# A change to a kernel

A Trainium2 kernel in raw Bass. Each change is traced through the code before it is run; then its result is given, and at the end why.

## The inputs

From the reference program:

~~~python
kernel_name = 'mk_perceiver_d1_seqx_r4_e643f4'
~~~

The reference program's inputs, by name, type and shape:

~~~text
x: float32 [32, 64, 256]
ctx_1024: float32 [32, 1601, 256]
_lenS2: int32 [32]
L0_xattn_Wk: float32 [256, 256]
L0_xattn_bk: float32 [256]
L0_xattn_Wq: float32 [256, 256]
L0_xattn_bq: float32 [256]
L0_xattn_Wv: float32 [256, 256]
L0_xattn_bv: float32 [256]
L0_attn_W_w: float32 [768, 256]
L0_attn_W_b: float32 [768]
L0_attn_proj_w: float32 [256, 256]
L0_attn_proj_b: float32 [256]
L0_attn_ln_g: float32 [256]
L0_attn_ln_b: float32 [256]
L0_attn_rpb: float32 [1023, 16]
L0_ffn_w_gate: float32 [768, 256]
L0_ffn_w_up: float32 [768, 256]
L0_ffn_w_down: float32 [256, 768]
~~~

## The kernel

This version passes the check below. Parts that the changes do not touch are left out, as marked.

~~~python
from contextlib import ExitStack
import numpy as np
import concourse.bass as bass
from concourse import mybir
ALU = mybir.AluOpType
ACT = mybir.ActivationFunctionType
AX = mybir.AxisListType
F32 = mybir.dt.float32
F16 = mybir.dt.float16
I32 = mybir.dt.int32
P = 128
B, SQ, D, H = 32, 64, 256, 16
DH = D // H
LK = 1601
KT = D // P
ROWS = B * SQ
TILES = ROWS // P
PAIRS = H // 2
NT = -(-LK // P)
LAST = LK - (NT - 1) * P
CH = 512
HALF = 2 * CH
NCH = -(-LK // CH)
W_SCALE = 256.0
MASK = 32768.0
ROW_M, ROW_MASK, KROWS = 96, 104, 105
Q_SCALE = 0.25 / W_SCALE
LN_EPS = 1e-5
ROUND = 12582912.0
VW = DH + 1
def chunk(c):
    return c * CH, min((c + 1) * CH, LK)
C_ID, C_HM, C_DM, C_IQ, C_HQ = 0, 128, 130, 138, 202
C_ALL = C_HQ + 2
# ... lines 35 to 45 left out
SCHEDULE = [
# ... lines 47 to 62 left out
UNITS = [x for x in SCHEDULE if x[0] in ("K", "V", "MX", "MT", "OT")]
PER = {k: sum(x[0] == k for x in SCHEDULE) for k in ("K", "V", "MX", "MT", "OT", "ST", "PV", "CH", "QS")}
RING = 3
OSTEPS = 5
A_MX = 16
def k_part(i):
    if i < 6:
        return slice(i % 2, i % 2 + 1), *chunk(i // 2)
    return slice(0, KT), *chunk(3)
def k_written(n, i):
    return (PER["K"] + 1) * n + (i + 1 if i < 6 else 8)
def mx_part(i):
    if i < A_MX:
        return i // 4, [(i // 4 + 4 * (i % 4 // 2), 0)], i % 2
# ... lines 77 to 84 stand in the diff
    dve.wait_ge(step, first + 2)
    dve.tensor_tensor(t, t, ve, ALU.mult).then_inc(step, 1)
    dve.wait_ge(step, first + 3)
    dve.tensor_scalar(t, t, -0.5, 1.5, ALU.mult, ALU.add).then_inc(step, 1)
    dve.wait_ge(step, first + 4)
    dve.tensor_tensor(r, r, t, ALU.mult).then_inc(step, 1)
    dve.wait_ge(step, first + 5)
def cross_attention(nc, sb, ctx, dram):
    def alloc(name, shape, dt):
        return ctx.enter_context(nc.sbuf_tensor(name, shape, dt))
    def psum(name, shape):
        return ctx.enter_context(nc.psum_tensor(name, shape, F32))
    def sem(name):
        return ctx.enter_context(nc.semaphore(name))
# ... lines 99 to 104 stand in the diff
    WV_HI = alloc("WV_HI", [P, KT, D], F16)
    WV_LO = alloc("WV_LO", [P, KT, D], F16)
    BQ = alloc("BQ", [P, KT], F32)
    BK = alloc("BK", [P, KT], F32)
    BV = alloc("BV", [P, D], F32)
    LENI = alloc("LENI", [P, B], I32)
    LEN = alloc("LEN", [P, B], F32)
    LENP = alloc("LENP", [B, 1], F32)
    LENPI = alloc("LENPI", [B, 1], I32)
# ... lines 114 to 119 left out
    STK_MEM = [alloc(f"STK{u}", [P, PAIRS * LK], F16) for u in range(2)]
    STK = [mem[:, :].rearrange("p (j t) -> p j t", j=PAIRS) for mem in STK_MEM]
    V = [alloc(f"V{u}", [P, NT, H, VW], F32) for u in range(2)]
    PR = alloc("PR", [P, 2, H * SQ], F32)
    QSTK = alloc("QSTK", [P, PAIRS, ROWS], F16)
    QS = alloc("QS", [P, 2, PAIRS, 2, SQ], F16)
    MXP = alloc("MXP", [P, PAIRS, NCH], F32)
    MCOL = alloc("MCOL", [P, P], F32)
# ... lines 128 to 131 left out
    O_PS = psum("O_PS", [P, 512])
    W_PS = [psum(f"W_PS{i}", [P, 512]) for i in range(RING)]
    V1 = V[1][:, :, :, :].rearrange("p t h v -> p (t h v)")
    TOKI = V1[0:B, 0:LK]
    KMH = V1[0:B, LK + 1:2 * LK + 1].bitcast(F16)[:, 0:LK]
    QMR = V1[32:33, 0:ROWS // 2].bitcast(F16)
# ... lines 138 to 157 stand in the diff
    stk_a = [sem(f"stk_a{c}") for c in range(4)]
    stk_b = [sem(f"stk_b{c}") for c in range(4)]
    v_ps, v_sb = sem("v_ps"), sem("v_sb")
    qs_ready = sem("qs_ready")
# ... lines 162 to 185 stand in the diff
                break
        if kind == "K":
            need(eng, k_32, k_written(at + 2, i))
        elif kind == "V":
            need(eng, v_sb, PER["V"] * (at + 1) + i + 1)
        elif kind == "MX":
            need(eng, mx_done, PER["MX"] * (at + 1) + i + 1)
        elif kind == "MT":
# ... lines 194 to 220 stand in the diff
        def load(n):
            need(sp, ctx_lo, 2 * n)
            for k in range(KT):
                sp.dma_start(CTX[:, k, :], dram["ctx_t"][bass.ds(n, 1), k * P:(k + 1) * P, :].rearrange("a p t -> p (a t)"))\
                    .then_inc(in_ctx, 16)
        def stack(n, u, half):
            lo, hi = (0, HALF) if half == 0 else (HALF, LK)
            done = stk_a if half == 0 else stk_b
            if half == 0:
                need(sp, s_ps, NT * (n - 1))
            sp.wait_ge(k_lo, PER["K"] * n + (4 if half == 0 else 7))
            if half == 0:
                sp.dma_start(STK[u][ROW_MASK:ROW_MASK + 1, :, :],
                             dram["kmask"][bass.ds(n, 1), :].rearrange("a (o t) -> a o t", o=1).broadcast_to([1, PAIRS, LK]))\
                    .then_inc(stk_m, 16)
            for c in range(4):
                rows = slice(32 * c, 32 * c + 32)
                for q, part in enumerate((K_HI, K_LO, K_HI)):
                    sp.dma_start(STK[u][32 * q:32 * q + 32, c::4, lo:hi], part[rows, :, lo:hi]).then_inc(done[c], 16)
        def query_stack(lo, hi, done):
            for c in range(4):
# ... lines 242 to 281 stand in the diff
            k32 = K32[:, i % 4, 0:size].rearrange("p (m t) -> p m t", t=hi - lo)
            pool.wait_ge(k_32, k_written(n, i))
            if i == 0:
                for c in range(4):
                    need(pool, stk_a[c], 48 * n)
            elif i == 4:
                for c in range(4):
                    need(pool, stk_b[c], 48 * n)
            zero = MCOL[:, 0:1].unsqueeze(2).broadcast_to([P, m.stop - m.start, hi - lo])
            pool.tensor_tensor(K_HI[:, m, lo:hi], k32, zero, ALU.add).then_inc(k_hi, 1)
            pool.wait_ge(k_hi, PER["K"] * n + i + 1)
            pool.tensor_tensor(K_LO[:, m, lo:hi], k32, K_HI[:, m, lo:hi], ALU.subtract).then_inc(k_lo, 1)
        def ctx_low(n, u, half):
            lo, hi = (0, HALF) if half == 0 else (HALF, LK)
# ... lines 296 to 328 stand in the diff
                    free_bank(pe, b, pos)
                    bank = W_PS[pos % RING]
                if kind == "ST":
                    par = (u + i) % 2
                    if i == 0:
                        pe.wait_ge(m_rows, b + 1)
                    need(pe, p_sb, NT * b + i - 1)
                    m = P if i < NT - 1 else LAST
                    for j in range(PAIRS):
                        last = pe.matmul(S_PS[par][0:m, j * 2 * SQ:(j + 1) * 2 * SQ],
                                         STK[u][0:KROWS, j, i * P:i * P + m], QS[0:KROWS, u, j, :, :],
                                         start=True, stop=True)
                    last.then_inc(s_ps, 1)
                elif kind == "PV":
                    par = (u + i) % 2
                    m = P if i < NT - 1 else LAST
# ... lines 345 to 350 stand in the diff
                        last = pe.matmul(O_PS[r:r + VW, (h // 4) * SQ:(h // 4 + 1) * SQ],
                                         V[u][0:m, i, h, :], PR[0:m, par, h * SQ:(h + 1) * SQ],
                                         start=(i == 0 and h < 4), stop=(i == NT - 1), skip_group_check=True)
                    last.then_inc(pv_done, 1)
                elif kind == "K":
                    n = b + 2
                    ms, lo, hi = k_part(i)
# ... lines 358 to 364 left out
                elif kind == "V":
                    for s in range(2 if i < 6 else 1):
                        t = 2 * i + s
                        lo, hi = t * P, min((t + 1) * P, LK)
# ... lines 369 to 371 left out
                                             start=(e == 0), stop=(e == 5), skip_group_check=True)
                    last.then_inc(v_ps, 1)
                elif kind == "MX":
                    n = b + 1
                    c, todo, at = mx_part(i)
                    lo, hi = chunk(at)
# ... lines 378 to 385 stand in the diff
                        pe.wait_ge(stk_b[c], 48 * (n + 1))
                    for j, s in todo:
                        last = pe.matmul(bank[:, s * LAST:s * LAST + hi - lo], QS[0:KROWS, w, j, :, :],
                                         STK[w][0:KROWS, j, lo:hi], start=True, stop=True, skip_group_check=True)
                    last.then_inc(mx_ps, 1)
                elif kind == "MT":
                    pe.wait_ge(m_col, b + 2)
                    pe.transpose(bank[:, 0:P], MCOL[:, :], CST[:, C_ID:C_ID + P]).then_inc(m_ps, 1)
# ... lines 394 to 398 left out
        def turn(r):
            for t in range(4 * r, 4 * r + 4):
                pe.wait_ge(xn_ready, t + 1)
                if t % 2 == 0 and t >= 4:
                    pe.wait_ge(xt_lo, t // 2 - 1)
                for k in range(KT):
                    last = pe.transpose(XT_BANK[t // 2 % 2][:, (2 * k + t % 2) * P:(2 * k + t % 2 + 1) * P],
                                        XN[:, t % 4, k * P:(k + 1) * P], CST[:, C_ID:C_ID + P])
                last.then_inc(xt_ps, 1)
# ... lines 408 to 435 stand in the diff
            last = pe.transpose(W_PS[0][0:SQ, g4 * P:(g4 + 1) * P], OSB[:, g4, :], CST[:, C_ID:C_ID + P])
# ... lines 437 to 460 stand in the diff
                    m = P if i < NT - 1 else LAST
                    act.wait_ge(s_ps, NT * b + i + 1)
                    need(act, pv_done, NT * b + i - 1)
                    nc.scalar.activation(PR[0:m, par, :], S_PS[par][0:m, :], ACT.Exp).then_inc(p_sb, 1)
                elif kind == "K":
                    n = b + 2
                    ms, lo, hi = k_part(i)
                    act.wait_ge(k_ps, PER["K"] * n + i + 1)
                    need(act, k_lo, PER["K"] * n + i - 3)
                    for s, m in enumerate(range(ms.start, ms.stop)):
                        cols = slice(s * LAST, s * LAST + hi - lo)
                        nc.scalar.activation(K32[:, i % 4, cols], bank[:, cols], ACT.Identity,
                                             bias=BK[:, m:m + 1], scale=1 / W_SCALE).then_inc(k_32, 1)
                elif kind == "V":
                    n = b + 1
                    act.wait_ge(v_ps, PER["V"] * n + i + 1)
                    need(act, pv_done, NT * (n - 1))
                    t0, t1, m = (2 * i, 2 * i + 2, P) if i < 6 else (12, 13, LAST)
# ... lines 479 to 518 stand in the diff
            need(dve, v_ps, PER["V"] * (n - 1))
            dve.tensor_copy(CTX_HI[:, u, :, lo:hi], CTX[:, :, lo:hi]).then_inc(ctx_hi, 1)
        def query_stack(n, w):
            need(dve, s_ps, NT * (n - 1))
            for a in range(2):
                dve.tensor_scalar(QS[0:KROWS, w, :, a, :], QSTK[0:KROWS, :, bass.ds(n * SQ, SQ)],
                                  CST[0:KROWS, C_HQ + a:C_HQ + a + 1], None, ALU.mult).then_inc(qs_ready, 1)
        def part_max(n, i, bank):
            dve.wait_ge(mx_ps, PER["MX"] * n + i + 1)
            if i == 0:
                need(dve, m_col, n)
            if i < 24:
                _, todo, at = mx_part(i)
                j = todo[0][0]
                dve.tensor_reduce(MXP[:, j, at:at + 1], bank[:, :], AX.X, ALU.max).then_inc(mx_done, 1)
            else:
                g4 = 4 * (i - 24)
                dve.tensor_reduce(MXP[:, g4:g4 + 4, 3], bank[:, 0:4 * LAST].rearrange("p (j t) -> p j t", j=4),
                                  AX.X, ALU.max).then_inc(mx_done, 1)
            if i == PER["MX"] - 1:
                dve.wait_ge(mx_done, PER["MX"] * (n + 1))
                need(dve, m_ps, n)
                dve.tensor_reduce(MCOL[:, ROW_M:ROW_M + PAIRS], MXP[:, :, :], AX.X, ALU.max).then_inc(m_col, 1)
        def max_rows(n, w, bank):
            dve.wait_ge(m_ps, n + 1)
            rows = slice(ROW_M, ROW_M + PAIRS)
            dve.tensor_tensor(QS[rows, w].rearrange("p j a q -> p j (a q)"),
# ... lines 546 to 557 stand in the diff
            dve.tensor_tensor(OTMP[rows], heads[:, :, 0:DH], RDEN[rows, :].unsqueeze(2).broadcast_to([SQ, H, DH]),
                              ALU.mult).then_inc(o_step, 1)
            dve.wait_ge(o_step, o + 2)
# ... lines 561 to 574 stand in the diff
                elif kind == "MX":
                    part_max(n, i, bank)
# ... lines 577 to 591 stand in the diff
                dve.tensor_tensor(XT_LO[:, :, cols], XT_BANK[v % 2].rearrange("p (k r) -> p k r", k=KT),
# ... lines 593 to 652 stand in the diff
def self_attention(nc, sb, ctx, dram):
    def alloc(name, shape, dt):
        return ctx.enter_context(nc.sbuf_tensor(name, shape, dt))
    def psum(name, shape):
        return ctx.enter_context(nc.psum_tensor(name, shape, F32))
    def sem(name):
        return ctx.enter_context(nc.semaphore(name))
    X, CST, STAT = sb["X"], sb["CST"], sb["STAT"]
    XN = alloc("XN2", [P, TILES, D], F32)
    XHI = alloc("XHI", [P, KT, ROWS], F16)
    XLO = alloc("XLO", [P, KT, ROWS], F16)
    MV = alloc("MV2", [P, TILES, 2], F32)
    VE, SD, RS, VT = (alloc(s, [P, TILES], F32) for s in ("VE2", "SD2", "RS2", "VT2"))
# ... lines 666 to 668 left out
    BQK = alloc("BQK", [P, 4], F32)
# ... lines 670 to 676 left out
    V = alloc("V2", [P, TILES, D], F32)
# ... lines 678 to 681 left out
    T = alloc("T", [P, 2, PAIRS, 2, SQ], F32)
    MX = alloc("MX2", [P, 2, PAIRS, 2], F32)
    SM = alloc("SM2", [P, 2, PAIRS, 2], F32)
    PT = XHI[:, :, :].rearrange("p k r -> p (k r)").bitcast(F32).rearrange("p (u j r) -> p u j r", u=2, j=PAIRS)
    OT = XLO[:, 0, :].bitcast(F32).rearrange("p (u g r) -> p u g r", u=2, g=4)
    S_PS = [psum(f"S2_PS{i}", [P, 1024]) for i in range(2)]
    T_PS = psum("T2_PS", [P, 1024])
    O_PS = psum("O2_PS", [P, 512])
# ... lines 690 to 694 left out
    sm = {s: sem(s) for s in names}
# ... lines 696 to 698 left out
    def _(sp):
        sp.dma_start(WRAW[:, :, :], dram["w_t"].rearrange("(k p) n -> p k n", p=P)).then_inc(sm["in_w2"], 16)
        sp.dma_start(BQK[:, :], dram["bqk"]).then_inc(sm["in_small"], 16)
        for tile, name in ((BV, "bv2"), (BP, "bp"), (LG, "ln_g"), (LB, "ln_b")):
            sp.dma_start(tile[:, :], dram[name].rearrange("(a d) -> a d", a=1).broadcast_to([P, D])).then_inc(sm["in_small"], 16)
# ... lines 704 to 726 left out
    def need(eng, s, value):
        if isinstance(value, int) and value <= 0:
            return
        eng.wait_ge(s, value)
    @block.tensor
    def _(pe):
# ... lines 733 to 741 left out
        for i in range(16):
            m, lo = qk_unit(i)
# ... lines 744 to 751 left out
        for v in range(TILES // 2):
# ... lines 753 to 756 left out
            for s in range(2):
                lo = (2 * v + s) * P
# ... lines 759 to 768 left out
        def body(s, u):
# ... lines 770 to 808 left out
    def _(act):
# ... lines 810 to 816 left out
        for i in range(16):
            m, lo = qk_unit(i)
            act.wait_ge(sm["qk_ps"], i + 1)
            nc.scalar.activation(QK_HI[:, m, lo:lo + CH], RINGS[2 + i % 2], ACT.Identity,
                                 bias=BQK[:, m:m + 1], scale=1 / W_SCALE).then_inc(sm["qk_hi"], 1)
        act.wait_ge(sm["v2_sb"], TILES // 2)
        act.wait_ge(sm["zeroed"], 2)
        def body(s, u):
            if live(s, 2):
                t = s - 2
                act.wait_ge(sm["p2_ps"], t + 1)
                need(act, sm["pv2"], t - 1)
                nc.scalar.activation(PT[:, u, :, :], T_PS[:, :].rearrange("p (j r) -> p j r", j=PAIRS), ACT.Copy)\
                    .then_inc(sm["pt_sb"], 1)
            if live(s, 2):
                t = s - 2
                act.wait_ge(sm["pv2"], t + 1)
                need(act, sm["y_ps"], t - 1)
                nc.scalar.activation(OT[:, u, :, :], O_PS[:, :].rearrange("p (g r) -> p g r", g=4), ACT.Copy)\
                    .then_inc(sm["ot_sb"], 1)
            if live(s, 1):
                t = s - 1
                need(act, sm["pv2"], t - 1)
                for w in range(2):
                    rows = slice(64 * w, 64 * w + 64)
                    nc.scalar.activation(VS[rows, 1 - u, w, :], V[rows, bass.ds(t, 1), :].rearrange("p a d -> p (a d)"), ACT.Copy)\
                        .then_inc(sm["vs"], 1)
            if live(s, 0):
                act.wait_ge(sm["t_sub"], s + 1)
                nc.scalar.activation(T[:, u], T[:, u], ACT.Exp).then_inc(sm["t_exp"], 1)
# ... lines 847 to 854 left out
    def _(pool):
# ... lines 856 to 861 left out
        for i in range(16):
            m, lo = qk_unit(i)
# ... lines 864 to 869 left out
        def body(s, u):
            if live(s, 1):
                t = s - 1
                pool.wait_ge(sm["t_sum"], 2 * t + 2)
                pool.tensor_tensor(T[:, 1 - u], T[:, 1 - u], SM[:, 1 - u].unsqueeze(3).broadcast_to([P, PAIRS, 2, SQ]),
                                   ALU.mult).then_inc(sm["t_norm"], 1)
            if live(s, 0):
                pool.wait_ge(sm["t_max"], s + 1)
                pool.tensor_tensor(T[:, u], T[:, u], MX[:, u].unsqueeze(3).broadcast_to([P, PAIRS, 2, SQ]),
                                   ALU.subtract).then_inc(sm["t_sub"], 1)
# ... lines 880 to 886 left out
    def _(dve):
# ... lines 888 to 897 left out
        for v in range(TILES // 2):
            cols = slice(2 * v * P, (2 * v + 2) * P)
# ... lines 900 to 928 left out
        def body(s, u):
            if live(s, 1):
                t = s - 1
                dve.wait_ge(sm["t_exp"], t + 1)
                need(dve, sm["t_norm"], t - 1)
                dve.tensor_reduce(SM[:, 1 - u], T[:, 1 - u], AX.X, ALU.add).then_inc(sm["t_sum"], 1)
                dve.wait_ge(sm["t_sum"], 2 * t + 1)
                dve.reciprocal(SM[:, 1 - u], SM[:, 1 - u]).then_inc(sm["t_sum"], 1)
            if live(s, 0):
                dve.wait_ge(sm["s2_ps"], s + 1)
                need(dve, sm["p2_ps"], s - 1)
                for w in range(2):
                    dve.scalar_tensor_tensor(T[:, u, :, w, :],
                                             S_PS[u][:, :].rearrange("p (j w k) -> p j w k", j=PAIRS, w=2)[:, :, w, :],
                                             1 / 16, BIAS[:, :, :], ALU.mult, ALU.add).then_inc(sm["t_a"], 1)
                dve.wait_ge(sm["t_a"], 2 * s + 2)
                need(dve, sm["t_sub"], s - 1)
                dve.tensor_reduce(MX[:, u], T[:, u], AX.X, ALU.max).then_inc(sm["t_max"], 1)
            if live(s, -1):
                queries(s + 1, 1 - u)
            if live(s, 3):
                t = s - 3
                dve.wait_ge(sm["y_ps"], t + 1)
                y = XN[:, bass.ds(t, 1), :].rearrange("p a d -> p (a d)")
                dve.tensor_tensor(y, Y_PS[:, 0:D], y, ALU.add).then_inc(sm["y_sb"], 1)
                dve.wait_ge(sm["y_sb"], t + 1)
                dve.bn_stats(STAT[:, bass.ds(t, 1), :].rearrange("p a s -> p (a s)"), y).then_inc(sm["y_stat"], 1)
# ... lines 956 to 974 left out
def feed_forward(nc, sb, ctx, dram):
    def alloc(name, shape, dt):
        return ctx.enter_context(nc.sbuf_tensor(name, shape, dt))
    def psum(name, shape):
        return ctx.enter_context(nc.psum_tensor(name, shape, F32))
    X, CST = sb["X"], sb["CST"]
    NBLK = INNER * D // P // WBLOCK
    XN = alloc("XN3", [P, TILES, D], F32)
    XT_HI, XT_LO = alloc("XT3_HI", [P, KT, ROWS], F16), alloc("XT3_LO", [P, KT, ROWS], F16)
    MV = alloc("MV3", [P, TILES, 2], F32)
    VE, SD, RS, VT = (alloc(s, [P, TILES], F32) for s in ("VE3", "SD3", "RS3", "VT3"))
# ... lines 986 to 1003 left out
    W_PS = [psum(f"W3_PS{i}", [P, 512]) for i in range(6)]
# ... lines 1005 to 1054 left out
            pool.tensor_tensor(blk, blk, wide(WI), ALU.mult).then_inc(sm["w_step"], 1)
            pool.wait_ge(sm["w_step"], n + 1)
            pool.tensor_scalar(blk, blk, ROUND, ROUND, ALU.add, ALU.subtract).then_inc(sm["w_step"], 1)
            pool.wait_ge(sm["w_step"], n + 2)
            pool.tensor_scalar(blk, blk, -W_MAX - 1, W_MAX, ALU.max, ALU.min).then_inc(sm["w_step"], 1)
            pool.wait_ge(sm["w_step"], n + 3)
            pool.tensor_tensor(blk, blk, wide(WS), ALU.mult).then_inc(sm["w_step"], 1)
# ... lines 1062 to 1200 left out
        for lo, hi in OUT_COLS:
# ... lines 1202 to 1244 left out
            dve.tensor_copy(A1[0:1, col], A1[0:1, col]).then_inc(sm["scale"], 1)
        scales(0)
        for t in range(TILES):
            dve.tensor_scalar(XN[:, t, :], XN[:, t, :], INV[:, 0:1], ROUND, ALU.mult, ALU.add).then_inc(sm["xr"], 1)
# ... lines 1249 to 1330 left out
        for c, (lo, hi) in enumerate(OUT_COLS):
# ... lines 1332 to 1342 left out
def program(nc, out, **dram):
    with ExitStack() as top:
        kmask = nc.dram_tensor("kmask", (B, LK), F16).ap()
        sb = {"X": top.enter_context(nc.sbuf_tensor("X", [P, TILES, D], F32)),
              "CST": top.enter_context(nc.sbuf_tensor("CST", [P, C_ALL], F32)),
              "STAT": top.enter_context(nc.sbuf_tensor("STAT", [P, TILES, 6], F32))}
        dram = dict(dram, kmask=kmask, out=out)
# ... lines 1350 to 1356 left out
    rows = np.zeros((4, 32, 4, D), w.dtype)
# ... lines 1358 to 1360 left out
    index = np.arange(SQ)[None, :] - np.arange(SQ)[:, None] + SQ - 1
# ... lines 1362 to 1369 left out
        wq_t=c(np.asarray(inp["L0_xattn_Wq"]).T), bq=c(np.asarray(inp["L0_xattn_bq"]).reshape(KT, P).T),
# ... lines 1371 to 1376 left out
        cst=constants(), tok=np.arange(LK, dtype=np.float32).reshape(1, LK))
# ... lines 1378 to 1390 left out
~~~

## The check

Each version is built for the chip and then run in the instruction-level simulator with its race detector on. The run must end, and the outputs must be finite and agree with the reference within bounds. A version can fail by a data race, a semaphore race, a deadlock, NaN or inf, wrong values, a read of memory that it has not written, or a refusal by the build. The simulator fills memory that was never written with NaN and refuses most reads of bytes that still belong to an earlier tile.

## Change 1, to the kernel above

~~~diff
--- before.py
+++ after.py
@@ -77,8 +77,8 @@
     if i < 24:
         return i % 8 // 2, [(i % 8 // 2 + 4 * (i % 2), 0)], 2
     return None, [(4 * (i - 24) + s, s) for s in range(4)], 3
-def inverse_deviation(dve, ve, sd, r, t, step, sqrt_ready, first):
-    dve.wait_ge(sqrt_ready, 1)
+def inverse_deviation(dve, ve, sd, r, t, step, sqrt_ready, roots, first):
+    dve.wait_ge(sqrt_ready, roots)
     dve.reciprocal(r, sd).then_inc(step, 1)
     dve.wait_ge(step, first + 1)
     dve.tensor_tensor(t, r, r, ALU.mult).then_inc(step, 1)
@@ -99,6 +99,7 @@
     X, CST, STAT = sb["X"], sb["CST"], sb["STAT"]
     MV = alloc("MV", [P, TILES, 2], F32)
     RSTD = alloc("RSTD", [P, TILES], F32)
+    NMR = alloc("NMR", [P, TILES], F32)
     VE, SD, VT = alloc("VE", [P, TILES], F32), alloc("SD", [P, TILES], F32), alloc("VT", [P, TILES], F32)
     WK_HI = alloc("WK_HI", [P, KT, D], F16)
     WK_LO = alloc("WK_LO", [P, KT, D], F16)
@@ -138,20 +139,24 @@
     XN = V1[:, 2500:2500 + 4 * D].rearrange("p (a d) -> p a d", a=4)
     PRF = PR[:, :, :].rearrange("p a r -> p (a r)")
     W_RAW = [PRF[:, i * KT * D:(i + 1) * KT * D].rearrange("p (k n) -> p k n", k=KT) for i in range(3)]
-    Q32 = PRF[:, 0:KT * CH].rearrange("p (m r) -> p m r", m=KT)
+    Q32 = [PRF[:, i * KT * CH:(i + 1) * KT * CH].rearrange("p (m r) -> p m r", m=KT) for i in range(2)]
     XT_HI, XT_LO = (STK_MEM[1][:, i * KT * ROWS:(i + 1) * KT * ROWS].rearrange("p (k r) -> p k r", k=KT) for i in range(2))
     QMASK = STK_MEM[1][:, 2 * KT * ROWS:2 * KT * ROWS + 2 * ROWS].bitcast(F32)
     WQ_HI, WQ_LO = (CTX_HI[:, 1, i, 0:KT * D].rearrange("p (k n) -> p k n", k=KT) for i in range(2))
     XT_BANK = [S_PS[0][:, i * CH:(i + 1) * CH] for i in range(2)]
     Q_BANK = [S_PS[1][:, i * CH:(i + 1) * CH] for i in range(2)]
     QCH = ROWS // CH
-    in_x, in_cst, in_wq, in_b, in_tok, in_ctx = (sem(s) for s in ("in_x", "in_cst", "in_wq", "in_b", "in_tok", "in_ctx"))
+    EARLY = CH // P
+    LATE = 2 * EARLY + 5
+    in_x0, in_x1, in_cst, in_wq, in_b, in_tok, in_ctx = (sem(s) for s in ("in_x0", "in_x1", "in_cst", "in_wq", "in_b", "in_tok", "in_ctx"))
     in_wk, in_wv = sem("in_wk"), sem("in_wv")
-    ln_step, ln_stat, xn_ready, xt_ps, xt_hi, xt_lo = (sem(s) for s in ("ln_step", "ln_stat", "xn_ready", "xt_ps", "xt_hi", "xt_lo"))
-    wk_step, wq_step, wv_step = sem("wk_step"), sem("wq_step"), sem("wv_step")
-    mask_ready, mask_out, init_done, pool_init, stk_ones = (sem(s) for s in ("mask_ready", "mask_out", "init_done", "pool_init", "stk_ones"))
-    root_ready, q_mask, q_ps, q_32, q_hi, q_lo = (sem(s) for s in ("root_ready", "q_mask", "q_ps", "q_32", "q_hi", "q_lo"))
+    stat, len_step, xn_ready, xt_ps, xt_hi, xt_lo = (sem(s) for s in ("stat", "len_step", "xn_ready", "xt_ps", "xt_hi", "xt_lo"))
+    w_step = sem("w_step")
+    mask_ready, mask_out, zeroed, constant = (sem(s) for s in ("mask_ready", "mask_out", "zeroed", "constant"))
+    root, q_mask, q_ps, q_32, q_hi, q_lo0, q_lo = (sem(s) for s in ("root", "q_mask", "q_ps", "q_32", "q_hi", "q_lo0", "q_lo"))
     q_zero, q_first, q_rest = sem("q_zero"), sem("q_first"), sem("q_rest")
+    WQ_DONE, WK_DONE, WV_DONE = 3, 6, 9
+    V_ONES, STK_ONES = (2, 4), (3, 5)
     ctx_hi, ctx_lo = sem("ctx_hi"), sem("ctx_lo")
     k_ps, k_hi, k_32, k_lo = sem("k_ps"), sem("k_hi"), sem("k_32"), sem("k_lo")
     stk_m = sem("stk_m")
@@ -162,24 +167,21 @@
     mx_ps, mx_done, m_col, m_ps, m_rows = (sem(s) for s in ("mx_ps", "mx_done", "m_col", "m_ps", "m_rows"))
     s_ps, p_sb, pv_done, o_sb, o_ps, o_step = (sem(s) for s in ("s_ps", "p_sb", "pv_done", "o_sb", "o_ps", "o_step"))
     def need(eng, s, value):
-        if isinstance(value, int) and value <= 0:
-            return
-        eng.wait_ge(s, value)
+        if value > 0:
+            eng.wait_ge(s, value)
+    def flags(b):
+        return 0 <= b, 0 <= b + 1 < B, 0 <= b + 2 < B
     def skipped(kind, b):
-        if not isinstance(b, int):
-            return False
-        if kind == "K":
-            return not 0 <= b + 2 < B
         if kind == "OT":
             return b < 1
-        return not 0 <= b + 1 < B
+        return not flags(b)[{"ST": 0, "PV": 0, "K": 2, "CH": 2}.get(kind, 1)]
     def free_bank(eng, b, pos):
         at, p = b, pos
         while True:
             p -= RING
             if p < 0:
                 at, p = at - 1, max(q for q in range(len(UNITS)) if q % RING == pos % RING)
-                if isinstance(at, int) and at < -2:
+                if at < -2:
                     return
             kind, i = UNITS[p]
             if not skipped(kind, at):
@@ -194,27 +196,10 @@
             need(eng, m_rows, at + 2)
         elif kind == "OT":
             need(eng, o_step, OSTEPS * (at - 1) + 2)
-    def items(b, attend, prepare, ahead):
+    def items(b):
         for kind, i in SCHEDULE:
-            if kind in ("ST", "PV") and not attend:
-                continue
-            if kind in ("QS", "V", "MX", "MT") and not prepare:
-                continue
-            if kind in ("K", "CH") and not ahead:
-                continue
-            if kind == "OT" and isinstance(b, int) and b < 1:
-                continue
-            yield kind, i, (UNITS.index((kind, i)) if (kind, i) in UNITS else None)
-    def run(eng, body):
-        for b in range(2):
-            body(0, b, True, True, True, True)
-        with eng.Fori(1, B // 2 - 2) as g:
-            body(g, 0, True, True, True, True)
-            body(g, 1, True, True, True, True)
-        body(B // 2 - 2, 0, True, True, True, True)
-        body(B // 2 - 2, 1, True, True, True, False)
-        body(B // 2 - 1, 0, True, True, False, False)
-        body(B // 2 - 1, 1, True, False, False, False)
+            if not skipped(kind, b):
+                yield kind, i, (UNITS.index((kind, i)) if (kind, i) in UNITS else None)
     block = ctx.enter_context(nc.Block())
     @block.sync
     def _(sp):
@@ -242,40 +227,42 @@
                 rows = slice(32 * c, 32 * c + 32)
                 for q, part in enumerate((XT_HI, XT_HI, XT_LO)):
                     sp.dma_start(QSTK[32 * q:32 * q + 32, c::4, lo:hi], part[rows, :, lo:hi]).then_inc(done, 16)
+            sp.dma_start(QSTK[ROW_MASK:ROW_MASK + 1, :, lo:hi], QMR[:, lo:hi].unsqueeze(1).broadcast_to([1, PAIRS, hi - lo]))\
+                .then_inc(done, 16)
+        x = dram["x"].rearrange("(t p) d -> p t d", p=P)
+        sp.dma_start(X[:, 0:EARLY, :], x[:, 0:EARLY, :]).then_inc(in_x0, 16)
         sp.dma_start(W_RAW[0], dram["wk_t"].rearrange("(k p) n -> p k n", p=P)).then_inc(in_wk, 16)
         load(0)
-        sp.dma_start(X[:, :, :], dram["x"].rearrange("(t p) d -> p t d", p=P)).then_inc(in_x, 16)
+        sp.dma_start(X[:, EARLY:TILES, :], x[:, EARLY:TILES, :]).then_inc(in_x1, 16)
         sp.wait_ge(mask_ready, 1)
         sp.dma_start(dram["kmask"], KMH).then_inc(mask_out, 16)
+        sp.wait_ge(q_hi, 1)
+        sp.wait_ge(q_lo0, 1)
+        sp.wait_ge(q_mask, 3)
+        query_stack(0, CH, q_first)
         load(1)
         sp.wait_ge(mask_out, 16)
         stack(0, 0, 0)
-        sp.wait_ge(q_lo, 1)
-        sp.wait_ge(q_mask, 3)
-        sp.wait_ge(q_zero, 1)
-        query_stack(0, CH, q_first)
-        sp.dma_start(QSTK[ROW_MASK:ROW_MASK + 1, :, :], QMR.unsqueeze(1).broadcast_to([1, PAIRS, ROWS])).then_inc(q_first, 16)
         stack(0, 0, 1)
-        sp.wait_ge(q_lo, QCH)
+        sp.wait_ge(q_hi, QCH)
+        sp.wait_ge(q_lo, QCH - 1)
+        sp.wait_ge(q_mask, 6)
         query_stack(CH, ROWS, q_rest)
         load(2)
         sp.wait_ge(q_first, 16 * 13)
-        sp.wait_ge(q_rest, 16 * 12)
-        def body(g, u, attend, prepare, ahead, fetch):
-            b = 2 * g + u
-            if prepare:
-                stack(b + 1, 1 - u, 0)
-                stack(b + 1, 1 - u, 1)
-            if fetch:
+        sp.wait_ge(q_rest, 16 * 13)
+        for b in range(B - 1):
+            stack(b + 1, (b + 1) % 2, 0)
+            stack(b + 1, (b + 1) % 2, 1)
+            if b + 3 < B:
                 load(b + 3)
-        run(sp, body)
     @block.gpsimd
     def _(pool):
-        pool.memset(MCOL[:, :], 0.0).then_inc(pool_init, 1)
-        pool.memset(V[0][:, :, :, DH:VW], 1.0).then_inc(pool_init, 1)
+        pool.memset(MCOL[:, :], 0.0).then_inc(constant, 1)
+        pool.memset(V[0][:, :, :, DH:VW], 1.0).then_inc(constant, 1)
         ones = float(np.ones(2, np.float16).view(np.float32)[0])
-        pool.wait_ge(pool_init, 2)
-        pool.memset(STK_MEM[0][ROW_M:ROW_MASK, :].bitcast(F32), ones).then_inc(stk_ones, 1)
+        pool.wait_ge(constant, V_ONES[0])
+        pool.memset(STK_MEM[0][ROW_M:ROW_MASK, :].bitcast(F32), ones).then_inc(constant, 1)
         def k_low(n, i):
             m, lo, hi = k_part(i)
             size = (m.stop - m.start) * (hi - lo)
@@ -296,33 +283,37 @@
             pool.wait_ge(ctx_hi, 2 * n + half + 1)
             pool.tensor_tensor(CTX_LO[:, u, :, lo:hi], CTX[:, :, lo:hi], CTX_HI[:, u, :, lo:hi],
                                ALU.subtract).then_inc(ctx_lo, 1)
-        def body(g, u, attend, prepare, ahead, fetch):
-            b = 2 * g + u
-            for kind, i, _ in items(b, attend, prepare, ahead):
+        def body(b):
+            u = b % 2
+            for kind, i, _ in items(b):
                 if kind == "K":
                     k_low(b + 2, i)
                 elif kind == "CH":
                     ctx_low(b + 2, u, i)
-        pool.wait_ge(stk_ones, 1)
-        body(-1, 0, False, False, True, True)
-        for r in range(QCH):
+        pool.wait_ge(constant, STK_ONES[0])
+        body(-2)
+        for r in range(1, QCH):
             cols = slice(r * CH, (r + 1) * CH)
             pool.wait_ge(q_hi, r + 1)
-            pool.tensor_tensor(XT_LO[:, :, cols], Q32, XT_HI[:, :, cols], ALU.subtract).then_inc(q_lo, 1)
-        body(-1, 1, False, True, True, True)
+            pool.tensor_tensor(XT_LO[:, :, cols], Q32[r % 2], XT_HI[:, :, cols], ALU.subtract).then_inc(q_lo, 1)
+        pool.wait_ge(q_lo, QCH - 1)
+        pool.memset(QSTK[ROW_M:ROW_MASK, :, CH:ROWS].bitcast(F32), 0.0).then_inc(q_zero, 1)
+        pool.wait_ge(q_zero, 1)
+        body(-1)
         pool.wait_ge(q_first, 16 * 13)
-        pool.wait_ge(q_rest, 16 * 12)
-        pool.memset(V[1][:, :, :, DH:VW], 1.0).then_inc(pool_init, 1)
-        pool.wait_ge(pool_init, 3)
-        pool.memset(STK_MEM[1][ROW_M:ROW_MASK, :].bitcast(F32), ones).then_inc(stk_ones, 1)
-        pool.wait_ge(stk_ones, 2)
-        run(pool, body)
+        pool.wait_ge(q_rest, 16 * 13)
+        pool.memset(V[1][:, :, :, DH:VW], 1.0).then_inc(constant, 1)
+        pool.wait_ge(constant, V_ONES[1])
+        pool.memset(STK_MEM[1][ROW_M:ROW_MASK, :].bitcast(F32), ones).then_inc(constant, 1)
+        pool.wait_ge(constant, STK_ONES[1])
+        for b in range(B):
+            body(b)
     @block.tensor
     def _(pe):
-        def body(g, u, attend, prepare, ahead, fetch):
-            b = 2 * g + u
+        def body(b):
+            u = b % 2
             w = 1 - u
-            for kind, i, pos in items(b, attend, prepare, ahead):
+            for kind, i, pos in items(b):
                 if pos is not None:
                     if kind == "OT":
                         pe.wait_ge(in_cst, 16)
@@ -345,6 +336,8 @@
                     if i == 0:
                         need(pe, o_sb, b)
                         pe.wait_ge(v_sb, PER["V"] * (b + 1))
+                        if b < 2:
+                            pe.wait_ge(constant, V_ONES[b])
                     pe.wait_ge(p_sb, NT * b + i + 1)
                     for h in range(H):
                         r = 32 * (h % 4)
@@ -378,8 +371,8 @@
                     if i == 0:
                         pe.wait_ge(stk_m, 16 * (n + 1))
                         pe.wait_ge(qs_ready, 2 * (n + 1))
-                        if isinstance(n, int) and n < 2:
-                            pe.wait_ge(stk_ones, n + 1)
+                        if n < 2:
+                            pe.wait_ge(constant, STK_ONES[n])
                     if i < A_MX and i % 4 == 0:
                         pe.wait_ge(stk_a[c], 48 * (n + 1))
                     elif A_MX <= i < 24 and i % 2 == 0:
@@ -408,28 +401,28 @@
         def query(r):
             pe.wait_ge(xt_lo, 2 * r + 2)
             need(pe, q_32, KT * r)
+            pe.wait_ge(w_step, WQ_DONE)
             parts = [(WQ_HI, XT_HI), (WQ_HI, XT_LO), (WQ_LO, XT_HI)]
             for m in range(KT):
                 for e, (a, k) in enumerate([(x, k) for x in parts for k in range(KT)]):
                     last = pe.matmul(Q_BANK[m], a[0][:, k, m * P:(m + 1) * P], a[1][:, k, r * CH:(r + 1) * CH],
                                      start=(e == 0), stop=(e == 5))
             last.then_inc(q_ps, 1)
-        pe.wait_ge(wk_step, 3)
-        body(-1, 0, False, False, True, True)
         pe.wait_ge(in_cst, 16)
         turn(0)
+        query(0)
+        pe.wait_ge(w_step, WK_DONE)
+        body(-2)
         turn(1)
-        pe.wait_ge(wq_step, 3)
-        for r in range(QCH):
+        for r in range(1, QCH):
             query(r)
-            if r + 2 < QCH:
-                turn(r + 2)
-        pe.wait_ge(wv_step, 3)
-        pe.wait_ge(init_done, 2)
-        pe.wait_ge(pool_init, 2)
-        body(-1, 1, False, True, True, True)
-        pe.wait_ge(pool_init, 3)
-        run(pe, body)
+            if r + 1 < QCH:
+                turn(r + 1)
+        pe.wait_ge(w_step, WV_DONE)
+        pe.wait_ge(zeroed, 1)
+        pe.wait_ge(constant, 1)
+        for b in range(-1, B):
+            body(b)
         pe.wait_ge(o_sb, B)
         pe.wait_ge(o_step, OSTEPS * (B - 2) + 2)
         for g4 in range(4):
@@ -437,24 +430,24 @@
         last.then_inc(o_ps, 1)
     @block.scalar
     def _(act):
+        act.dma_start(CST[:, :], dram["cst"]).then_inc(in_cst, 16)
+        act.dma_start(W_RAW[1], dram["wq_t"].rearrange("(k p) n -> p k n", p=P)).then_inc(in_wq, 16)
         small = ((LENI[:, :], dram["lens"].broadcast_to([P, B])), (LENPI[:, :], dram["lens"].rearrange("a b -> b a")),
                  (BQ[:, :], dram["bq"]), (BK[:, :], dram["bk"]),
                  (BV[:, :], dram["bv"].rearrange("(a d) -> a d", a=1).broadcast_to([P, D])))
         for dst, src in small:
             act.dma_start(dst, src).then_inc(in_b, 16)
         act.dma_start(TOKI, dram["tok"].broadcast_to([B, LK])).then_inc(in_tok, 16)
-        act.dma_start(CST[:, :], dram["cst"]).then_inc(in_cst, 16)
-        act.dma_start(W_RAW[1], dram["wq_t"].rearrange("(k p) n -> p k n", p=P)).then_inc(in_wq, 16)
         act.dma_start(W_RAW[2], dram["wv_t"].rearrange("(k p) n -> p k n", p=P)).then_inc(in_wv, 16)
         def o_copy(b):
             act.wait_ge(pv_done, NT * (b + 1))
             need(act, o_ps, b)
             nc.scalar.activation(OSB[:, :, :], O_PS[:, 0:4 * SQ].rearrange("p (g q) -> p g q", g=4), ACT.Copy)\
                 .then_inc(o_sb, 1)
-        def body(g, u, attend, prepare, ahead, fetch):
-            b = 2 * g + u
+        def body(b):
+            u = b % 2
             w = 1 - u
-            for kind, i, pos in items(b, attend, prepare, ahead):
+            for kind, i, pos in items(b):
                 bank = W_PS[pos % RING] if pos is not None else None
                 if kind == "ST":
                     par = (u + i) % 2
@@ -479,40 +472,56 @@
                     nc.scalar.activation(V[w][0:m, t0:t1, :, 0:DH],
                                          bank[0:m, 0:(t1 - t0) * D].rearrange("p (t h d) -> p t h d", t=t1 - t0, h=H),
                                          ACT.Copy, scale=1 / W_SCALE).then_inc(v_sb, 1)
-            if attend:
+            if b >= 0:
                 o_copy(b)
         def normal_high(r):
             for v in (2 * r, 2 * r + 1):
                 act.wait_ge(xt_ps, 2 * v + 2)
                 nc.scalar.activation(XT_HI[:, :, 2 * v * P:(2 * v + 2) * P], XT_BANK[v % 2].rearrange("p (k r) -> p k r", k=KT),
                                      ACT.Copy).then_inc(xt_hi, 1)
+        def query_high(r):
+            act.wait_ge(q_32, KT * (r + 1))
+            nc.scalar.activation(XT_HI[:, :, r * CH:(r + 1) * CH], Q32[r % 2], ACT.Copy).then_inc(q_hi, 1)
+        def normal_rows(r):
+            for t in range(4 * r, 4 * r + 4):
+                act.wait_ge(xt_ps, t - 3)
+                nc.scalar.activation(XN[:, t % 4, :], X[:, t, :], ACT.Identity, bias=NMR[:, t:t + 1], scale=RSTD[:, t:t + 1])\
+                    .then_inc(xn_ready, 1)
+        act.wait_ge(stat, 2 * EARLY + 1)
+        nc.scalar.activation(SD[:, 0:EARLY], VE[:, 0:EARLY], ACT.Sqrt).then_inc(root, 1)
+        normal_high(0)
+        query_high(0)
         act.wait_ge(in_b, 16 * 5)
-        body(-1, 0, False, False, True, True)
-        act.wait_ge(ln_stat, 2 * TILES + 1)
-        nc.scalar.activation(SD[:, :], VE[:, :], ACT.Sqrt).then_inc(root_ready, 1)
-        normal_high(0)
+        body(-2)
+        act.wait_ge(stat, LATE + 2 * (TILES - EARLY) + 1)
+        nc.scalar.activation(SD[:, EARLY:TILES], VE[:, EARLY:TILES], ACT.Sqrt).then_inc(root, 1)
+        act.wait_ge(stat, LATE + 2 * (TILES - EARLY) + 6)
+        normal_rows(1)
         normal_high(1)
-        for r in range(QCH):
-            act.wait_ge(q_32, KT * (r + 1))
-            nc.scalar.activation(XT_HI[:, :, r * CH:(r + 1) * CH], Q32, ACT.Copy).then_inc(q_hi, 1)
-            if r + 2 < QCH:
-                normal_high(r + 2)
-        body(-1, 1, False, True, True, True)
-        act.wait_ge(q_lo, QCH)
-        act.wait_ge(wv_step, 3)
+        for r in range(1, QCH):
+            if r + 1 < QCH:
+                normal_rows(r + 1)
+            query_high(r)
+            if r + 1 < QCH:
+                normal_high(r + 1)
+        body(-1)
+        act.wait_ge(q_lo, QCH - 1)
+        act.wait_ge(w_step, WV_DONE)
         act.wait_ge(q_first, 16 * 13)
-        act.wait_ge(q_rest, 16 * 12)
-        run(act, body)
+        act.wait_ge(q_rest, 16 * 13)
+        for b in range(B):
+            body(b)
     @block.vector
     def _(dve):
-        dve.memset(O_PS[:, :], 0.0).then_inc(init_done, 1)
-        def split_w(raw, hi, lo, landed, step):
+        dve.memset(O_PS[:, :], 0.0).then_inc(zeroed, 1)
+        dve.memset(QSTK[ROW_M:ROW_MASK, :, 0:CH].bitcast(F32), 0.0).then_inc(zeroed, 1)
+        def split_w(raw, hi, lo, landed, first):
             dve.wait_ge(landed, 16)
-            dve.tensor_scalar(raw, raw, W_SCALE, None, ALU.mult).then_inc(step, 1)
-            dve.wait_ge(step, 1)
-            dve.tensor_copy(hi, raw).then_inc(step, 1)
-            dve.wait_ge(step, 2)
-            dve.tensor_tensor(lo, raw, hi, ALU.subtract).then_inc(step, 1)
+            dve.tensor_scalar(raw, raw, W_SCALE, None, ALU.mult).then_inc(w_step, 1)
+            dve.wait_ge(w_step, first + 1)
+            dve.tensor_copy(hi, raw).then_inc(w_step, 1)
+            dve.wait_ge(w_step, first + 2)
+            dve.tensor_tensor(lo, raw, hi, ALU.subtract).then_inc(w_step, 1)
         def ctx_high(n, u, half):
             lo, hi = (0, HALF) if half == 0 else (HALF, LK)
             dve.wait_ge(in_ctx, 16 * KT * (n + 1))
@@ -546,12 +555,12 @@
                               bank[rows, 0:P].unsqueeze(1).broadcast_to([PAIRS, PAIRS, P]),
                               CST[rows, C_DM:C_DM + PAIRS].unsqueeze(2).broadcast_to([PAIRS, PAIRS, P]),
                               ALU.mult).then_inc(m_rows, 1)
-        def out_rows(b, u, tile, bank):
+        def out_rows(b, bank):
             o = OSTEPS * b
-            rows = slice(64 * u, 64 * u + 64)
+            tile = b // 2
+            rows = slice(64 * (b % 2), 64 * (b % 2) + 64)
             dve.wait_ge(o_ps, b + 1)
-            if not isinstance(b, int) or b > 0:
-                dve.wait_ge(o_step, o)
+            need(dve, o_step, o)
             heads = bank[0:SQ, :].rearrange("p (h d) -> p h d", h=H)
             dve.reciprocal(RDEN[rows, :], heads[:, :, DH]).then_inc(o_step, 1)
             dve.wait_ge(o_step, o + 1)
@@ -561,14 +570,14 @@
             o2 = OTMP[rows].rearrange("p h d -> p (h d)")
             dve.tensor_tensor(o2, o2, BV[rows, :], ALU.add).then_inc(o_step, 1)
             dve.wait_ge(o_step, o + 3)
-            xr = X[rows, bass.ds(tile, 1), :].rearrange("p a d -> p (a d)")
+            xr = X[rows, tile, :]
             dve.tensor_tensor(xr, xr, o2, ALU.add).then_inc(o_step, 1)
             dve.wait_ge(o_step, o + 4)
-            dve.bn_stats(STAT[rows, bass.ds(tile, 1), :].rearrange("p a s -> p (a s)"), xr).then_inc(o_step, 1)
-        def body(g, u, attend, prepare, ahead, fetch):
-            b = 2 * g + u
+            dve.bn_stats(STAT[rows, tile, :], xr).then_inc(o_step, 1)
+        def body(b):
+            u = b % 2
             n, w = b + 1, 1 - u
-            for kind, i, pos in items(b, attend, prepare, ahead):
+            for kind, i, pos in items(b):
                 bank = W_PS[pos % RING] if pos is not None else None
                 if kind == "QS":
                     query_stack(n, w)
@@ -577,15 +586,10 @@
                 elif kind == "MT":
                     max_rows(n, w, bank)
                 elif kind == "OT":
-                    out_rows(b - 1, 1 - u, g - 1 + u, bank)
+                    out_rows(b - 1, bank)
                 elif kind == "CH":
                     ctx_high(b + 2, u, i)
-        def normal_rows(r):
-            for t in range(4 * r, 4 * r + 4):
-                if t >= 4:
-                    dve.wait_ge(xt_ps, t - 3)
-                dve.tensor_scalar(XN[:, t % 4, :], X[:, t, :], MV[:, t, 0:1], RSTD[:, t:t + 1],
-                                  ALU.subtract, ALU.mult).then_inc(xn_ready, 1)
+        def normal_low(r):
             for v in (2 * r, 2 * r + 1):
                 cols = slice(2 * v * P, (2 * v + 2) * P)
                 dve.wait_ge(xt_hi, v + 1)
@@ -593,60 +597,86 @@
                                   XT_HI[:, :, cols], ALU.subtract).then_inc(xt_lo, 1)
         def query_rows(r):
             dve.wait_ge(q_ps, r + 1)
-            need(dve, q_lo, r)
+            if r == 0:
+                dve.wait_ge(w_step, WK_DONE)
+            if r == 1:
+                dve.wait_ge(w_step, WV_DONE)
+            if r >= 2:
+                dve.wait_ge(q_hi, r - 1)
+            if r == 2:
+                dve.wait_ge(q_lo0, 1)
+            if r == 3:
+                dve.wait_ge(q_lo, 1)
             for m in range(KT):
-                dve.scalar_tensor_tensor(Q32[:, m, :], Q_BANK[m], BQ[:, m:m + 1], QMASK[:, r * CH:(r + 1) * CH],
+                dve.scalar_tensor_tensor(Q32[r % 2][:, m, :], Q_BANK[m], BQ[:, m:m + 1], QMASK[:, r * CH:(r + 1) * CH],
                                          ALU.add, ALU.mult).then_inc(q_32, 1)
-        split_w(W_RAW[0], WK_HI[:, :, :], WK_LO[:, :, :], in_wk, wk_step)
-        dve.memset(QSTK[ROW_M:P, :, :].rearrange("p j r -> p (j r)").bitcast(F32), 0.0).then_inc(q_zero, 1)
+        def statistics(tiles, landed, base):
+            dve.wait_ge(landed, 16)
+            for t in tiles:
+                dve.bn_stats(STAT[:, t, :], X[:, t, :]).then_inc(stat, 1)
+            dve.wait_ge(stat, base + len(tiles))
+            for t in tiles:
+                dve.bn_aggr(MV[:, t, :], STAT[:, t, :]).then_inc(stat, 1)
+            dve.wait_ge(stat, base + 2 * len(tiles))
+            span = slice(tiles[0], tiles[-1] + 1)
+            dve.tensor_scalar(VE[:, span], MV[:, span, 1], LN_EPS, None, ALU.add).then_inc(stat, 1)
+            return span, base + 2 * len(tiles) + 1
+        def query_mask(lo, hi, first):
+            b0, b1 = lo // SQ, hi // SQ
+            qm = QMASK[:, lo:hi].rearrange("p (b q) -> p b q", q=SQ)
+            dve.tensor_tensor(qm, CST[:, C_IQ:C_IQ + SQ].unsqueeze(1).broadcast_to([P, b1 - b0, SQ]),
+                              LEN[:, b0:b1].unsqueeze(2).broadcast_to([P, b1 - b0, SQ]), ALU.is_lt).then_inc(q_mask, 1)
+            dve.wait_ge(q_mask, first + 1)
+            dve.tensor_scalar(QMR[:, lo:hi], QMASK[32:33, lo:hi], MASK, None, ALU.mult).then_inc(q_mask, 1)
+            dve.wait_ge(q_mask, first + 2)
+            dve.tensor_scalar(QMASK[:, lo:hi], QMASK[:, lo:hi], Q_SCALE, None, ALU.mult).then_inc(q_mask, 1)
+            dve.wait_ge(q_mask, first + 3)
+        early, first = statistics(list(range(EARLY)), in_x0, 0)
+        split_w(W_RAW[1], WQ_HI, WQ_LO, in_wq, 0)
+        inverse_deviation(dve, VE[:, early], SD[:, early], RSTD[:, early], VT[:, early], stat, root, 1, first)
+        for t in range(EARLY):
+            dve.tensor_scalar(XN[:, t % 4, :], X[:, t, :], MV[:, t, 0:1], RSTD[:, t:t + 1],
+                              ALU.subtract, ALU.mult).then_inc(xn_ready, 1)
+        dve.wait_ge(in_cst, 16)
         dve.wait_ge(in_b, 16 * 5)
-        dve.tensor_copy(LEN[:, :], LENI[:, :]).then_inc(init_done, 1)
-        dve.tensor_scalar(BQ[:, :], BQ[:, :], W_SCALE, None, ALU.mult).then_inc(ln_step, 1)
-        dve.tensor_copy(LENP[:, :], LENPI[:, :]).then_inc(ln_step, 1)
-        dve.wait_ge(ln_step, 2)
+        dve.tensor_copy(LEN[:, :], LENI[:, :]).then_inc(len_step, 1)
+        dve.tensor_scalar(BQ[:, :], BQ[:, :], W_SCALE, None, ALU.mult).then_inc(len_step, 1)
+        dve.tensor_copy(LENP[:, :], LENPI[:, :]).then_inc(len_step, 1)
+        dve.wait_ge(len_step, 3)
+        query_mask(0, CH, 0)
+        normal_low(0)
+        split_w(W_RAW[0], WK_HI[:, :, :], WK_LO[:, :, :], in_wk, 3)
+        body(-2)
+        query_rows(0)
+        dve.wait_ge(q_hi, 1)
+        dve.tensor_tensor(XT_LO[:, :, 0:CH], Q32[0], XT_HI[:, :, 0:CH], ALU.subtract).then_inc(q_lo0, 1)
         dve.wait_ge(in_tok, 16)
         dve.tensor_scalar(KMH, TOKI, LENP[:, 0:1], -MASK, ALU.is_ge, ALU.mult).then_inc(mask_ready, 1)
-        body(-1, 0, False, False, True, True)
-        dve.wait_ge(in_x, 16)
-        for t in range(TILES):
-            dve.bn_stats(STAT[:, t, :], X[:, t, :]).then_inc(ln_stat, 1)
-        dve.wait_ge(ln_stat, TILES)
-        for t in range(TILES):
-            dve.bn_aggr(MV[:, t, :], STAT[:, t, :]).then_inc(ln_stat, 1)
-        dve.wait_ge(ln_stat, 2 * TILES)
-        dve.tensor_scalar(VE[:, :], MV[:, :, 1], LN_EPS, None, ALU.add).then_inc(ln_stat, 1)
-        split_w(W_RAW[1], WQ_HI, WQ_LO, in_wq, wq_step)
-        dve.wait_ge(in_cst, 16)
-        dve.wait_ge(init_done, 2)
-        qm = QMASK.rearrange("p (b q) -> p b q", b=B)
-        dve.tensor_tensor(qm, CST[:, C_IQ:C_IQ + SQ].unsqueeze(1).broadcast_to([P, B, SQ]),
-                          LEN[:, :].unsqueeze(2).broadcast_to([P, B, SQ]), ALU.is_lt).then_inc(q_mask, 1)
-        dve.wait_ge(q_mask, 1)
-        inverse_deviation(dve, VE[:, :], SD[:, :], RSTD[:, :], VT[:, :], ln_stat, root_ready, 2 * TILES + 1)
-        dve.wait_ge(mask_out, 16)
-        dve.tensor_scalar(QMR, QMASK[32:33], MASK, None, ALU.mult).then_inc(q_mask, 1)
-        dve.wait_ge(q_mask, 2)
-        dve.tensor_scalar(QMASK, QMASK, Q_SCALE, None, ALU.mult).then_inc(q_mask, 1)
-        normal_rows(0)
-        normal_rows(1)
-        dve.wait_ge(q_mask, 3)
-        for r in range(QCH):
+        late, first = statistics(list(range(EARLY, TILES)), in_x1, LATE)
+        split_w(W_RAW[2], WV_HI[:, :, :], WV_LO[:, :, :], in_wv, 6)
+        query_mask(CH, ROWS, 3)
+        inverse_deviation(dve, VE[:, late], SD[:, late], RSTD[:, late], VT[:, late], stat, root, 2, first)
+        dve.scalar_tensor_tensor(NMR[:, late], MV[:, late, 0], -1.0, RSTD[:, late], ALU.mult, ALU.mult).then_inc(stat, 1)
+        normal_low(1)
+        for r in range(1, QCH):
             query_rows(r)
-            if r + 2 < QCH:
-                normal_rows(r + 2)
-        split_w(W_RAW[2], WV_HI[:, :, :], WV_LO[:, :, :], in_wv, wv_step)
+            if r + 1 < QCH:
+                normal_low(r + 1)
+        dve.wait_ge(zeroed, 2)
         dve.wait_ge(q_first, 16 * 13)
-        body(-1, 1, False, True, True, True)
-        dve.wait_ge(q_rest, 16 * 12)
-        run(dve, body)
-        out_rows(B - 1, 1, TILES - 1, W_PS[0])
+        body(-1)
+        dve.wait_ge(q_rest, 16 * 13)
+        dve.wait_ge(q_zero, 1)
+        for b in range(B):
+            body(b)
+        out_rows(B - 1, W_PS[0])
         dve.wait_ge(o_step, OSTEPS * B)
 def deviations(dve, stat, mv, ve, sd, r, t, step, root_ready, base=0):
     for i in range(TILES):
         dve.bn_aggr(mv[:, i, :], stat[:, i, :]).then_inc(step, 1)
     dve.wait_ge(step, base + TILES)
     dve.tensor_scalar(ve, mv[:, :, 1], LN_EPS, None, ALU.add).then_inc(step, 1)
-    inverse_deviation(dve, ve, sd, r, t, step, root_ready, base + TILES + 1)
+    inverse_deviation(dve, ve, sd, r, t, step, root_ready, 1, base + TILES + 1)
     dve.scalar_tensor_tensor(t, mv[:, :, 0], -1.0, r, ALU.mult, ALU.mult).then_inc(step, 1)
 LN_ROOT = TILES + 1
 LN_STEPS = TILES + 7
~~~

### Trace

1. Hunks in diff order.
- `inverse_deviation` gains a parameter `roots`, and the wait on `sqrt_ready` uses it.
- `NMR` is allocated, [128, 16] F32, 64 bytes per partition.
- `Q32` becomes two slots in `PR`. `EARLY`, `LATE`, `WQ_DONE`, `V_ONES` and similar constants appear. Semaphores are merged: `stat`, `w_step`, `constant`, `zeroed`, `len_step`.
- `flags`, `skipped`, `items` and `free_bank` use integers only; `run` with its loop goes away.
- SP: x is loaded in two parts, `query_stack` also moves row 104, and the order of loads changes.
- Pool: `constant` semaphore, `XT_LO` for r of 1 to 3 only, and a memset of `QSTK` columns CH to ROWS.
- PE: new waits on `constant` and `w_step`; `query(0)` moves before `body(-2)`.
- ACT: DMA order, `normal_rows` with `NMR`, and two Sqrt activations.
- DVE: `statistics`, `query_mask`, a shared `split_w`, `XT_LO` for r = 0, and early and late halves.
- `deviations` passes `1` for `roots`.

2. Constants. ROWS = 32*64 = 2048, TILES = 16, CH = 512, so `EARLY = CH // P` = 4 and `LATE = 2 * EARLY + 5` = 13. QCH = 4 and KT = 2.

3. Aliases in `PR` (2048 F32 per partition). `W_RAW[0]` is 0:512, `W_RAW[1]` 512:1024, `W_RAW[2]` 1024:1536; `Q32[0]` is 0:1024 and `Q32[1]` 1024:2048. Can `query_rows(0)` overwrite a raw weight still in use? It waits `w_step` for WK_DONE = 6, after both the Wq split (1 to 3) and the Wk split (4 to 6). `query_rows(1)` waits 9, after the Wv split. For r = 2 it waits `q_hi` 1 and `q_lo0` 1, both readers of slot 0; for r = 3, `q_hi` 2 and `q_lo` 1, both readers of slot 1. Closed.

4. Aliases in `V1`. `TOKI` takes partitions 0 to 31, columns 0:1601; `KMH` the same partitions from 1602 to about 2403; `QMR` partition 32; `XN` columns 2500:3524 of 3536. Does dropping the `mask_out` wait before `QMR` let it hit `KMH`? Partition 32 is outside 0 to 31, so it does not.

5. Possible cycle at start-up. DVE waits `root` 1 after the Wq split; ACT's first Sqrt waits `stat` at `2 * EARLY + 1` = 9. The early `statistics` gives 4 + 4 + 1 = 9, so ACT proceeds. PE `turn(0)` waits `xn_ready`, which DVE raises for tiles 0 to 3. `normal_low(0)` raises `xt_lo` to 2, `query(0)` runs, and `query_high(0)` on ACT waits `q_32` = 2. PE `body(-2)` waits `w_step` 6, which DVE raises before its own `body(-2)`. `load(0)` is issued by SP before any wait that blocks it. No cycle appears up to this point.

6. `QSTK` rows. Rows 96 to 103 are zeroed by DVE for columns 0:512 and by Pool for 512:2048; row 104 comes by DMA. The stack DMAs write rows 0 to 95. These do not overlap, and `QS` reads rows 0 to 104 only. The DMA count per half is 12 + 1 = 13, matching the waits `16 * 13`. DVE waits `zeroed` 2 before `body(-1)`, and `q_zero` before the later rows. Closed.

7. The `stat` count through the early half. `statistics(list(range(EARLY)), in_x0, 0)` returns first = 0 + 8 + 1 = 9. `inverse_deviation` then increments at the reciprocal (10), `t = r*r` (11), `t*ve` (12), the `tensor_scalar` (13) and `r*t` (14), and ends with `dve.wait_ge(step, first + 5)` = 14. That is five increments, all printed. So `stat` stands at 14 when the late half begins, but `LATE` is 13. Is a printed constant at odds with this count? `LN_STEPS = TILES + 7` is TILES aggregates + 1 + 5 + 1, which agrees with five. No other early `stat` increment exists; `len_step` takes the BQ and LEN instructions. The base is therefore one short.

8. The late half, `statistics(list(range(EARLY, TILES)), in_x1, LATE)`, with 12 tiles. The `bn_stats` raise `stat` from 15 (tile 4) to 26 (tile 15). The wait is `base + len(tiles)` = 25, met when tile 14's `bn_stats` completes. The loop then runs `bn_aggr(MV[:, 15, :], STAT[:, 15, :])` with no wait covering the increment to 26. Do the earlier `bn_aggr` instructions save it? None has a wait between. The Trainium skill's Vector-engine page says the pipeline drain does not make a same-engine read-after-write safe and that a semaphore is needed; it also says one intervening operation removed the staleness in measurement, which may save the values on silicon but gives the detector no recorded order. So the tile 15 read of `STAT` is unordered with its write.

9. The next wait is `base + 24` = 37. The aggregates raise `stat` to 38, so 37 is met after tile 14's aggregate. The following `tensor_scalar(VE[:, span], MV[:, span, 1], ...)` reads `MV` of tile 15, written by the instruction directly in front, without a covering wait. This is the adjacent case the same page warns of.

10. Across engines, ACT waits `stat` for `LATE + 2 * (TILES - EARLY) + 1` = 38. The `VE` write brings 39. At 38 only the aggregates are done, so `nc.scalar.activation(SD[:, EARLY:TILES], VE[:, EARLY:TILES], ACT.Sqrt)` may run while DVE still writes `VE`, or before it. Nothing else orders the pair; those bytes were not written earlier, since the early half covers columns 0:4 only. A read of NaN bytes is possible here too.

11. Later, first = 13 + 24 + 1 = 38. The reciprocal brings 40, and each wait from `first + 1` = 39 onward is one short, so `t = r*r` reads `r` uncovered. Final `stat` is 14 + 25 + 5 = 44 after RSTD and 45 after `NMR`. ACT's `LATE + 24 + 6` = 43 admits `normal_rows(1)` before the last RSTD multiply and before the `NMR` write. These are further races on the same count.

12. Remaining places. `split_w` uses first = 0, 3, 6, and each split makes 3 increments, which matches. `query_mask` uses first = 0 and 3, likewise. `V_ONES` (2, 4) and `STK_ONES` (3, 5) match Pool's order of increments: MCOL and V[0] give 2, the first stack rows 3, V[1] 4, the second stack rows 5. `constant` and `stat` each have one incrementing engine, so no wait there can be met by different engines' increments.

13. Weighing. No refusal by the build or cycle was found. The first fault met is the late `bn_aggr`/`VE` chain on `STAT` and `MV`, followed at once by ACT's Sqrt reading `VE` against DVE's write. The missing order holds on every schedule, since the waits are one short by count. The NaN or unwritten read in step 10 depends on timing and comes later than the first unordered pair. The forecast is a data race.

Verdict before the run: it fails with a data race (chance of passing: 3 in 100).

### Result

The version failed with a data race.

~~~text
RaceCondition: Single-core race (core 0)
READ(STAT) without proper synchronization with prior op WRITE(STAT) which is DVE instruction #52, but this READ is only synchronized with DVE instructions through #51.
Prior Instruction I-23455 : DVE BNStats out=[dt.float32@STAT_set+90:[[96, 128], [1, 6]]] in=[dt.float32@X_set+3840:[[4096, 128], [1, 256]]]  update:S[stat]++1
Current Instruction I-23468 : DVE BNStatsAggregate out=[dt.float32@MV_set+30:[[32, 128], [1, 2]]] in=[dt.float32@STAT_set+90:[[96, 128], [1, 6]]]  update:S[stat]++1
~~~

## Trying a fix

Steps 7 and 8 already find this fault: offset 90 is tile 15 of `STAT`, whose `BNStats` raises `stat` to 26 while the late wait asks 25, because `LATE` is 13 and the early half ends at 14. Step 11's last wait needs more: `NMR` brings 45, so its 6 becomes 7.

~~~diff
--- before.py
+++ after.py
@@ -148,5 +148,5 @@
     QCH = ROWS // CH
     EARLY = CH // P
-    LATE = 2 * EARLY + 5
+    LATE = 2 * EARLY + 6
     in_x0, in_x1, in_cst, in_wq, in_b, in_tok, in_ctx = (sem(s) for s in ("in_x0", "in_x1", "in_cst", "in_wq", "in_b", "in_tok", "in_ctx"))
     in_wk, in_wv = sem("in_wk"), sem("in_wv")
@@ -496,5 +496,5 @@
         act.wait_ge(stat, LATE + 2 * (TILES - EARLY) + 1)
         nc.scalar.activation(SD[:, EARLY:TILES], VE[:, EARLY:TILES], ACT.Sqrt).then_inc(root, 1)
-        act.wait_ge(stat, LATE + 2 * (TILES - EARLY) + 6)
+        act.wait_ge(stat, LATE + 2 * (TILES - EARLY) + 7)
         normal_rows(1)
         normal_high(1)
~~~

With `LATE` at 14 the late waits become 26, 38 and 40 to 44, and the first of ACT's two late waits becomes 39, the `VE` write. ACT's last wait becomes 45, the `NMR` write and the final count of `stat`, so it can be met and no deadlock follows from it. No space is added. The remaining risk is a second fault in the reordered start-up that the first one hid; the printed waits there show none, so a pass is likely. Chance of passing: 80 in 100.

The patched version passed the check.

The run confirms that the two lines together pass; the patched version was not run on a chip. The patch cures the fault: each late wait now names the increment of the write it guards. It gives up no part of the change and no overlap beyond what the reads need. Neither hunk was run alone, so the need for the 7 rests on the count. The printed lines show no further place to mend.

## Why change 1 failed

The rule behind the message: a read must be ordered after the write it uses, here by a wait that covers the increment of that write. Where the waits of a second phase count from a base on the shared semaphore, that base must be the full count of the first phase. Before the change one chain over all 16 tiles counted from zero, so no such base was needed.

On a chip the reported pair has eleven `bn_aggr` between, and the vector page found one intervening op enough, so that pair is probably safe (not run). The same constant also lets `VE` read `MV` right behind its write, the adjacent case that page measured stale, and lets ACT read `VE` at 38 before its write brings 39. Harm is likely.

The trace in hindsight. The forecast of a data race was right. Step 7 decided it by counting five increments against `LATE`, and step 8 named the pair that was reported; both hold. The result bears out step 8's point that the intervening operations give the detector no order. The further races of steps 9 to 11 share the constant, except that ACT's `+ 6` was also one short of `NMR` by itself. Whether NaN would have appeared (step 10) was not run. No deciding step rested on left-out lines.

To carry over. When several phases are merged onto one counting semaphore, add up every increment of the earlier phase, helpers included, and compare the sum with the base constant of the next; then check each other engine's absolute wait against the same running count.
